# A change to a kernel

A Trainium2 kernel in raw Bass. Each change is traced through the code before it is run; then its result is given, and at the end why.

## The inputs

From the reference program:

~~~python
kernel_name = 'mk_seq_preln_d2_jaxref_r4_53f6dd'
~~~

The reference program's inputs, by name, type and shape:

~~~text
L0_attn_x: float32 [4, 1024, 256]
L0_attn_ln_w: float32 [256]
L0_attn_ln_b: float32 [256]
L0_attn_Wi: float32 [64, 256]
L0_attn_bi: float32 [64]
L0_attn_Wf: float32 [64, 256]
L0_attn_bf: float32 [64]
L0_attn_Wz: float32 [64, 256]
L0_attn_bz: float32 [64]
L0_attn_Wo: float32 [64, 256]
L0_attn_bo: float32 [64]
L0_attn_Wp: float32 [256, 64]
L0_attn_bp: float32 [256]
L0_ffn_w12: float32 [8, 1024, 256]
L0_ffn_w3: float32 [8, 256, 512]
L0_ffn_gate_w: float32 [8, 256]
L1_attn_Q: float32 [64, 256, 16]
L1_attn_K: float32 [64, 256, 16]
L1_attn_V: float32 [64, 256, 16]
L1_attn_W: float32 [256, 64, 16]
L1_ffn_gate_w: bfloat16 [32, 256]
L1_ffn_bias: float32 [32]
L1_ffn_W1: bfloat16 [32, 256, 128]
L1_ffn_W3: bfloat16 [32, 256, 128]
L1_ffn_W2: bfloat16 [32, 128, 256]
L1_ffn_sw1: bfloat16 [128, 256]
L1_ffn_sw3: bfloat16 [128, 256]
L1_ffn_sw2: bfloat16 [256, 128]
~~~

## The kernel

This version passes the check below. Parts that the changes do not touch are left out, as marked.

~~~python
from contextlib import ExitStack
import concourse.bass as bass
from concourse import mybir
F32 = mybir.dt.float32
F32R = mybir.dt.float32r
BF16 = mybir.dt.bfloat16
I32 = mybir.dt.int32
U32 = mybir.dt.uint32
ALU = mybir.AluOpType
ACT = mybir.ActivationFunctionType
AX_X = mybir.AxisListType.X
P = 128
# ... lines 13 to 31 left out
def network(nc, x_in, a_params, w12T, w3T, gate0T, wqkT, wvT, woT, swT, bias1, ewT, out):
    B, S, D = x_in.shape
# ... lines 34 to 45 left out
    GT = G * P
    NG = T // GT
# ... lines 48 to 53 left out
    QT = S // P
# ... lines 55 to 69 left out
    with ExitStack() as ctx:
# ... lines 71 to 521 left out
        GP = 2 * S // GT
        LO_DVE = 6
        @block.sync
        def _(sp):
            for c in range(NG):
                sp.dma_start(X[:, c * G:(c + 1) * G, :], x_tiles[:, c * G:(c + 1) * G, :]).then_inc(s_x[c], 16)
                if c == GP - 1:
# ... lines 529 to 540 left out
            for g in range(GP):
# ... lines 542 to 550 left out
            for g in range(GP, NG):
# ... lines 552 to 691 left out
        def _(pool):
# ... lines 693 to 722 left out
            def low_weights(k, e):
                pool.wait_ge(s_wh, (1 - k) * E0 + (e + 1))
                cols = slice(e * 2 * H0, (e + 1) * 2 * H0)
                pool.tensor_tensor(b_w12l[:, k, cols], b_w12T[:, k, cols], b_w12h[k][:, cols].bitcast(F32), ALU.subtract).then_inc(s_wpl, 1)
# ... lines 727 to 737 left out
            for e in range(LO_DVE, E0):
                low_weights(0, e)
# ... lines 740 to 842 left out
                    add_rows(i * EBUF + (q + EBUF), i * (EBUF // 2) + (EBUF // 2 + q // 2), q)
        @block.scalar
        def _(act):
            st = Steps(act, s_act)
            act.wait_ge(s_aw, 16)
            for h in range(2):
                st.done(act.activation(a_wpT[h], a_wpT[h], ACT.Copy, scale=0.5))
            st.done(act.activation(a_hbo[:, :], a_bias[:, 3:4], ACT.Copy, scale=0.5))
            st.sync()
            act.sem_inc(s_we, 1)
            def make_rows(p, g):
                if p == 0 and g == 0:
                    act.wait_ge(s_stat, 1)
                if p == 1 and g == 0:
                    act.wait_ge(s_stat, 2)
                if p * GP + g >= 2:
                    act.wait_ge(s_atp, p * GP + (g - 1))
                for q in range(G):
                    n = g * G + q
                    act.activation(a_rows[g % 2][:, q, :], tile_of(p * (2 * QT), n), ACT.Identity, bias=a_shift[p][:, n:n + 1],
                                   scale=a_rstd[p][:, n:n + 1]).then_inc(s_axn, 1)
            def take_gate_xT(p, g):
                act.wait_ge(s_atp, p * GP + (g + 1))
                if p == 1:
                    act.wait_ge(s_agate, 8)
                for k in range(KD):
                    act.activation(a_xT[:, k, g * GT:(g + 1) * GT], PS[:, 6 - 2 * (g % 2) * (1 - p) + k, :], ACT.Identity,
                                   bias=a_lnb[:, k:k + 1], scale=a_lnw[:, k:k + 1]).then_inc(s_axT, 1)
            def take_gates(p, *halves):
                for n in halves:
                    g, c = n // 2, n % 2
                    act.wait_ge(s_agate, p * 8 + (n + 1))
                    dst = (a_lf[p], a_li[p], a_z, a_o)[g]
                    fn = (ACT.Identity, ACT.Identity, ACT.Tanh, ACT.Tanh)[g]
                    act.activation(dst[:, c * 512:(c + 1) * 512], PS[:, n % (4, 2)[p], :], fn,
                                   bias=a_hbo[:, 0:1] if g == 3 else a_bias[:, g:g + 1], scale=0.5 if g == 3 else 1.0).then_inc(s_agev, 1)
            def scan_exps(p, n):
                act.wait_ge(s_ascan, p * 3 + (n + 1))
                m = (a_fs, a_is, a_c[p])[n]
                act.activation(m[:, :], m[:, :], (ACT.Exp, ACT.Exp, ACT.Tanh)[n]).then_inc(s_aexp, 1)
            def take_xT(g):
                act.wait_ge(s_btp, g + 1)
                act.activation(b_xT[g % 2][:, :, :].rearrange("p k t -> p (k t)"),
                               PS[:, 6:8, :].rearrange("p a n -> p (a n)"), ACT.Copy).then_inc(s_bxT, 1)
            def router_exp(g):
                act.wait_ge(s_bgap, g + 1)
                act.activation(b_ex[:, :], b_gap[:, :], ACT.Exp).then_inc(s_bex, 1)
            def high_weights(k, half):
                act.wait_ge(s_bw, 16 * E0 * KD)
                for e in range(half * E0 // 2, (half + 1) * E0 // 2):
                    cols = slice(e * 2 * H0, (e + 1) * 2 * H0)
                    act.activation(b_w12h[k][:, cols], b_w12T[:, k, cols], ACT.Copy).then_inc(s_wh, 1)
            make_rows(0, 0)
            make_rows(0, 1)
            for g in range(GP):
                take_gate_xT(0, g)
                if g + 2 < GP:
                    make_rows(0, g + 2)
            take_gates(0, *range(6))
            scan_exps(0, 0)
            take_gates(0, 6)
            scan_exps(0, 1)
            take_gates(0, 7)
            make_rows(1, 0)
            make_rows(1, 1)
            scan_exps(0, 2)
            take_gate_xT(1, 0)
            make_rows(1, 2)
            take_gate_xT(1, 1)
            make_rows(1, 3)
            take_gate_xT(1, 2)
            take_gate_xT(1, 3)
            take_gates(1, 0, 1, 2, 3)
            take_xT(0)
            scan_exps(1, 0)
            scan_exps(1, 1)
            act.wait_ge(s_ah, 1)
            take_gates(1, 4, 5)
            router_exp(0)
            take_gates(1, 6, 7)
            scan_exps(1, 2)
            take_xT(1)
            for g in range(1, NG):
                if g + 1 < NG:
                    take_xT(g + 1)
                router_exp(g)
                if g in (GP - 1, GP):
                    high_weights(1, g + 1 - GP)
                if g == NG - 2:
                    act.wait_ge(s_bxn, NT)
                    act.wait_ge(s_xs, 16 * (NG + 1))
                if g >= NG - 2:
                    high_weights(0, g + 2 - NG)
            act.wait_ge(s_bplan, 1)
            empty_tails(act, range(E0 // 2, E0))
            def take_rows(n, j):
                act.wait_ge(s_btt, n + 3)
                act.activation(b_tT[0][:, j, :, :].rearrange("p k t -> p (k t)"), PS[:, 4, 0:D], ACT.Copy).then_inc(s_btT, 1)
            def tanh_half(n, j):
                act.wait_ge(s_bh1, n + 1)
                act.activation(b_sg[:, j, :], PS[:, 2 * j, :], ACT.Tanh, scale=0.5).then_inc(s_bsg, 1)
            def take_hidden(n, j):
                act.wait_ge(s_bht, n + 1)
                act.activation(b_hT[:, j, :, :].rearrange("p k t -> p (k t)"), PS[:, 5, :], ACT.Copy).then_inc(s_bhT, 1)
            def take_y(n, r):
                act.wait_ge(s_by, n + 1)
                act.wait_ge(s_btk, n + 3)
                if not (isinstance(n, int) and n < BY):
                    act.wait_ge(s_bst, n * 16 - 16 * (BY - 1))
                act.sem_inc(s_pass, 1)
                act.activation(b_y[:, r, :], PS[:, 6 + r % 2, 0:D], ACT.Identity, bias=zeros[:, 0:1],
                               scale=b_wt[:, r:r + 1]).then_inc(s_bye, 1)
            def tile_step(n, r):
                tanh_half(n, r % 2)
                take_hidden(n - 1, 1 - r % 2)
                if not (isinstance(n, int) and n == TILES0 - 1):
                    take_rows(n + 1, 1 - r % 2)
                take_y(n - 1, (r - 1) % BY)
            take_rows(0, 0)
            tanh_half(0, 0)
            take_rows(1, 1)
            for n in range(1, BY + 1):
                tile_step(n, n % BY)
                if n <= ZERO_PARTS:
                    part = T // ZERO_PARTS
                    act.dma_start(acc[0][(n - 1) * part:n * part, :].rearrange("(q p) d -> p q d", p=P),
                                  zeros[:, :].rearrange("p (a d) -> p a d", a=1).broadcast_to([P, part // P, D])).then_inc(s_dax, 16)
            with act.Fori(0, TILES0 // BY - 2) as i:
                for r in range(1, BY + 1):
                    tile_step(i * BY + (BY + r), r % BY)
            for n in range((TILES0 // BY - 1) * BY + 1, TILES0):
                tile_step(n, n % BY)
            take_hidden(TILES0 - 1, (TILES0 - 1) % 2)
            take_y(TILES0 - 1, (TILES0 - 1) % BY)
            finish_stage(act, 1)
            for m in c_q2 + c_k2:
                st.done(act.activation(m[DQ:P, :], zeros[DQ:P, 0:1].broadcast_to([P - DQ, S]), ACT.Copy))
            st.sync()
            act.wait_ge(s_cset, 1)
            act.sem_inc(s_cset, 1)
            def high_qk(H, nth, h):
                act.wait_ge(s_cw[h], nth * 16 + 16)
                act.activation(c_st[h][0][:, :, :], c_stf[h][:, :, :], ACT.Copy).then_inc(s_wh, 1)
            def high_v(a):
                act.wait_ge(s_gwv, 32)
                cols = slice(a * 512, (a + 1) * 512)
                act.activation(c_wv[0][:, :, cols], c_wvf[:, :, cols], ACT.Copy).then_inc(s_wh, 1)
            def make_xn(batch, g):
                act.wait_ge(s_stat, g + 3 if isinstance(batch, int) and batch == 0 else 5)
                if g == 0 and not (isinstance(batch, int) and batch <= 1):
                    act.wait_ge(s_dxs, batch * 32 - 32)
                    act.sem_inc(s_pass, 1)
                for q in range(G):
                    t = batch * QT + (g * G + q)
                    act.activation(xn[g][:, q, :], tile_of(t, 0), ACT.Identity, bias=shifts[:, bass.ds(t, 1)],
                                   scale=rstds[:, bass.ds(t, 1)]).then_inc(s_cxn, 1)
            def rows_of(b, g, n):
                act.wait_ge(s_stat, b + 5)
                if not (isinstance(g, int) and g < 2):
                    act.wait_ge(s_scat[n], g * (8 * G * K1) + (SCAT0 - 8 * n * G * K1))
                act.sem_inc(s_pass, 1)
                for q in range(G):
                    t = g * G + q
                    act.activation(r_rows[n][:, q, 0:D], tile_of(t, 0), ACT.Identity, bias=shifts[:, bass.ds(t, 1)],
                                   scale=rstds[:, bass.ds(t, 1)]).then_inc(s_dxn, 1)
            def last_rows(n):
                act.wait_ge(s_stat, B + (5 + n))
                act.wait_ge(s_scat[n], (NG - 2 + n) * (8 * G * K1) + (SCAT0 - 8 * n * G * K1))
                act.sem_inc(s_pass, 1)
# ... lines 1012 to 1015 left out
            def take_xT(batch, g, table):
                for k in range(KD):
                    act.wait_ge(s_ctp, batch * (KD * S // GT) + (g * KD + k + 1))
                    act.activation(c_xT[0][:, k, g * GT:(g + 1) * GT], PS[:, 2 + table[f"X{g * KD + k}"][0], :], ACT.Copy).then_inc(s_cxh, 1)
# ... lines 1020 to 1066 left out
            def head_exps(b, hp, h, nxt, route, tables):
# ... lines 1068 to 1081 left out
                if fetch:
                    take_xT(b + 1, 0, table)
# ... lines 1084 to 1090 left out
                if fetch:
                    take_xT(b + 1, 1, table)
# ... lines 1093 to 1097 left out
                for n, a in enumerate(ROUTE_AT * route):
                    if hd == a:
                        rows_of(b, b * 2 + (n - 2), n)
# ... lines 1101 to 1138 left out
            take_xT(0, 0, first_turns())
# ... lines 1140 to 1145 left out
            take_xT(0, 1, first_turns())
# ... lines 1147 to 1235 left out
        def _(dve):
            st = Steps(dve, s_dve)
            st.done(dve.memset(a_m[:, 0:1], 0.0))
            def x_statistics(p):
                for n in range(2 * QT):
                    if n % G == 0:
                        dve.wait_ge(s_x[p * GP + n // G], 16)
# ... lines 1243 to 1297 left out
                collect_moments(dve, st, p * (2 * QT), 2 * QT, a_stat, a_mv)
                all_rstds(dve, st, p * (2 * QT), 2 * QT)
            def low_weights(k, e):
                dve.wait_ge(s_wh, (1 - k) * E0 + (e + 1))
                cols = slice(e * 2 * H0, (e + 1) * 2 * H0)
                dve.tensor_tensor(b_w12l[:, k, cols], b_w12T[:, k, cols], b_w12h[k][:, cols].bitcast(F32), ALU.subtract).then_inc(s_wdl, 1)
            def rows_of(g):
                if g >= RBUF:
                    dve.wait_ge(s_bxnf, g - RBUF + 1)
                apply_norm(dve, g * G, b_rows[g % RBUF][:, :, 0:D], s_bxn)
            idx = b_idx[:, :, 0].rearrange("p (g k) -> p g k", g=G)
            def choose_pair(g):
                n = g % RBUF
                dve.wait_ge(s_bsc, g + 1)
                st.done(dve.tensor_copy(b_s8[:, :, :].rearrange("p g e -> p (g e)"), PS[:, 2 + g % 2, 0:G * E0]))
                st.sync()
                dve.memset(rtmp[:, :], 0.0)
                for q in range(G):
                    st.done(dve.max(b_top[:, q, :], b_s8[:, q, :]))
                st.sync()
                dve.memset(rtmp[:, :], 0.0)
                for q in range(G):
                    st.done(dve.max_index(b_ix[:, q, :], b_top[:, q, :], b_s8[:, q, :]))
                st.done(dve.tensor_tensor(b_gap[:, :], b_top[:, :, 1], b_top[:, :, 0], ALU.subtract))
                st.sync()
                dve.sem_inc(s_bgap, 1)
                st.done(dve.tensor_copy(idx, b_ix[:, :, 0:K0]))
                st.sync()
                st.done(dve.tensor_tensor(b_oh[:, :, :, :].rearrange("p g k e -> p (g k) e"),
                                          iota[:, 0:E0].rearrange("p (a e) -> p a e", a=1).broadcast_to([P, G * K0, E0]),
                                          b_idx[:, :, :].broadcast_to([P, G * K0, E0]), ALU.is_equal))
                st.done(dve.tensor_copy(b_rows[n][:, :, FIRST:FIRST + 1], idx[:, :, 0:1]))
                st.done(dve.tensor_copy(b_rows[n][:, :, TOK:TOK + 1].bitcast(U32), tokens[:, g * G:(g + 1) * G, :]))
                st.sync()
                st.done(dve.tensor_tensor(b_ohs[:, :, :], b_oh[:, :, 0, :], b_oh[:, :, 1, :], ALU.add))
                st.sync()
                dve.sem_inc(s_boh, 1)
            def place_pair(g):
                n = g % RBUF
                st.done(dve.tensor_reduce(b_gsum[:, :], b_ohs[:, :, :].rearrange("p g e -> p e g"), AX_X, ALU.add))
                dve.wait_ge(s_bex, g + 1)
                st.done(dve.tensor_scalar(b_den[:, :], b_ex[:, :], 1.0, None, ALU.add))
                st.sync()
                st.done(dve.reciprocal(b_den[:, :], b_den[:, :]))
                st.sync()
                st.done(dve.tensor_tensor(b_rows[n][:, :, SECOND], b_den[:, :], b_ex[:, :], ALU.mult))
                st.sync()
                st.done(dve.tensor_tensor(b_rows[n][:, :, GAP], b_den[:, :], b_rows[n][:, :, SECOND], ALU.subtract))
                dve.wait_ge(s_bpre, g + 1)
                pre = PS[:, 2 + g % 2, 256:256 + G * E0].rearrange("p (g e) -> p g e", g=G)
                for k in range(K0):
                    st.done(dve.tensor_tensor(b_tmp[:, :, k, :], b_oh[:, :, k, :], pre, ALU.mult))
                st.sync()
                dve.sem_inc(s_bpr, 1)
                st.done(dve.tensor_tensor(b_sum[:, :], b_sum[:, :], b_gsum[:, :], ALU.add))
                st.done(dve.tensor_reduce(b_pos[:, :, :].rearrange("p g k -> p (g k)"),
                                          b_tmp[:, :, :, :].rearrange("p g k e -> p (g k) e"), AX_X, ALU.add))
                st.sync()
                st.done(dve.scalar_tensor_tensor(b_slot[n][:, :, :], idx, float(REGION), b_pos[:, :, :], ALU.mult, ALU.add))
                st.sync()
                dve.sem_inc(s_bslot, 1)
            st.done(dve.memset(b_sum[:, :], 0.0))
            x_statistics(0)
            x_statistics(1)
            scan_states(0)
            scan_cells(0)
            make_h(0)
            add_projections(0, range(2 * QT))
            pair_moments(0)
            rows_of(0)
            rows_of(1)
            scan_states(1)
            choose_pair(0)
            place_pair(0)
            scan_cells(1)
            rows_of(2)
            make_h(1)
            rows_of(3)
            choose_pair(1)
            place_pair(1)
# ... lines 1378 to 1387 stand in the diff
                place_pair(g)
                if g < NG - 1:
                    low_weights(1, 2 * (g + 1 - GP))
                if g + 2 < NG:
                    rows_of(g + 2)
            dve.sem_inc(s_boh, 1)
            dve.wait_ge(s_bpre, NG + 1)
            st.done(dve.tensor_copy(b_cnt[:, :], PS[:, 0, 0:E0]))
            st.sync()
            st.done(dve.tensor_scalar(b_nti[:, :], b_cnt[:, :], float(P - 1), None, ALU.add))
            st.done(dve.scalar_tensor_tensor(b_zrow[:, :], iota[:, 0:E0], float(REGION), b_cnt[:, :], ALU.mult, ALU.add))
            st.sync()
            st.done(dve.tensor_copy(b_zrowi[:, :], b_zrow[:, :]))
            st.sync()
            dve.sem_inc(s_bplan, 1)
            st.done(dve.tensor_scalar(b_nti[:, :], b_nti[:, :], P.bit_length() - 1, None, ALU.logical_shift_right))
            st.sync()
            st.done(dve.tensor_copy(b_nt[:, :], b_nti[:, :]))
            st.sync()
            st.done(dve.tensor_tensor_scan(b_end[:, :], ones[:, 0:E0], b_nt[:, :], 0.0, ALU.mult, ALU.add))
            st.sync()
            tiles = iota[:, 0:TILES0]
            st.done(dve.memset(b_te[:, :], 0.0))
            st.done(dve.memset(b_ts[:, :], 0.0))
            for e in range(E0 - 1):
                st.sync()
                st.done(dve.tensor_scalar(b_tt[:, :], tiles, b_end[:, e:e + 1], b_end[:, e:e + 1], ALU.is_ge, ALU.mult))
                st.done(dve.scalar_tensor_tensor(b_te[:, :], tiles, b_end[:, e:e + 1], b_te[:, :], ALU.is_ge, ALU.add))
                st.sync()
                st.done(dve.tensor_tensor(b_ts[:, :], b_ts[:, :], b_tt[:, :], ALU.max))
            st.sync()
            st.done(dve.tensor_copy(b_tei[:, :], b_te[:, :]))
            st.done(dve.tensor_tensor(b_tt[:, :], tiles, b_ts[:, :], ALU.subtract))
            st.sync()
            st.done(dve.tensor_scalar(b_tt[:, :], b_tt[:, :], float(P), None, ALU.mult))
            st.sync()
            st.done(dve.scalar_tensor_tensor(b_tt[:, :], b_te[:, :], float(REGION), b_tt[:, :], ALU.mult, ALU.add))
            st.sync()
            st.done(dve.tensor_scalar(b_ts[:, :], tiles, b_end[:, E0 - 1:E0], None, ALU.is_lt))
            st.done(dve.tensor_scalar(b_tt[:, :], b_tt[:, :], b_zrow[:, E0 - 1:E0], None, ALU.subtract))
            st.sync()
            st.done(dve.tensor_tensor(b_tt[:, :], b_tt[:, :], b_ts[:, :], ALU.mult))
            st.sync()
            st.done(dve.tensor_scalar(b_rowi[:, :], b_tt[:, :], b_zrow[:, E0 - 1:E0], None, ALU.add))
            st.sync()
            dve.sem_inc(s_bplan, 1)
            def low_rows(n, j):
                dve.wait_ge(s_btT, n + 1)
                dve.tensor_tensor(b_tT[1][:, j, :, :].rearrange("p k t -> p (k t)"), PS[:, 4, 0:D],
                                  b_tT[0][:, j, :, :].rearrange("p k t -> p (k t)").bitcast(F32), ALU.subtract).then_inc(s_btl, 1)
            def tile_step(n, r):
                j = r % 2
                dve.wait_ge(s_bsg, n + 1)
                st.done(dve.scalar_tensor_tensor(b_hid[:, j, :], b_sg[:, j, :], 1.0, PS[:, 2 * j, :], ALU.add, ALU.mult))
                st.sync()
                dve.wait_ge(s_bh2, n + 1)
                dve.scalar_tensor_tensor(b_hid[:, j, :], b_hid[:, j, :], 0.5, PS[:, 2 * j + 1, :], ALU.mult,
                                         ALU.mult).then_inc(s_bhid, 1)
                if not (isinstance(n, int) and n == TILES0 - 1):
                    low_rows(n + 1, 1 - j)
                if not (isinstance(n, int) and n < BY):
                    dve.wait_ge(s_bst, n * 16 - 16 * (BY - 1))
                    dve.sem_inc(s_pass, 1)
                st.done(dve.tensor_copy(b_tok[:, r:r + 1], b_xt[:, j, TOK:TOK + 1].bitcast(U32)))
                st.done(dve.tensor_scalar(b_wt[:, r:r + 1], b_xt[:, j, FIRST:FIRST + 1], b_te[:, bass.ds(n, 1)], b_xt[:, j, GAP:GAP + 1],
                                          ALU.is_equal, ALU.mult))
                st.sync()
                dve.tensor_tensor(b_wt[:, r:r + 1], b_wt[:, r:r + 1], b_xt[:, j, SECOND:SECOND + 1], ALU.add).then_inc(s_btk, 1)
            for e in range(LO_DVE):
                low_weights(0, e)
            low_rows(0, 0)
            for n in range(BY):
                tile_step(n, n)
            with dve.Fori(0, TILES0 // BY - 2) as i:
                st.loop(i, TILES0 // BY - 2, 3 * BY)
                for r in range(BY):
                    tile_step(i * BY + (r + BY), r)
                st.end()
            for n in range((TILES0 // BY - 1) * BY, TILES0):
                tile_step(n, n % BY)
# ... lines 1468 to 1850 left out
                    x = X[:, g * G:(g + 1) * G, :].rearrange("p q d -> p (q d)")
                    if ready is None:
                        st.done(dve.tensor_tensor(x, x, sums[:, g * G:(g + 1) * G, :].rearrange("p q d -> p (q d)"), ALU.add))
                    else:
                        if g == 0:
                            st.sync()
                            dve.sem_inc(s_pass, 1)
                        dve.tensor_tensor(x, x, sums[:, g * G:(g + 1) * G, :].rearrange("p q d -> p (q d)"), ALU.add).then_inc(s_x4, 1)
        @block.tensor
        def _(pe):
            pe.wait_ge(s_const, 1)
            pe.wait_ge(s_we, 1)
            def gate_transposes(p, g):
                pe.wait_ge(s_axn, p * (GP * G) + G * (g + 1))
                if p * GP + g >= 2:
                    pe.wait_ge(s_axT, (p * GP + (g - 1 + p)) * KD)
                transpose_group(pe, 6 - 2 * (g % 2) * (1 - p), a_rows[g % 2]).then_inc(s_atp, 1)
            def gates(p, *halves):
                pe.wait_ge(s_axT, (p * GP + GP) * KD)
                for n in halves:
                    g, c, banks = n // 2, n % 2, (4, 2)[p]
                    if n >= banks:
                        pe.wait_ge(s_agev, p * 8 + (n - banks + 1))
                    elif p:
                        pe.wait_ge(s_agev, 8)
                    for b in range(2):
                        for k in range(KD):
                            ins = pe.matmul(PS[b * N:(b + 1) * N, n % banks, :], a_wT[:, k, g, :],
                                            a_xT[:, k, b * S + c * 512:b * S + (c + 1) * 512],
                                            start=(k == 0), stop=(k == KD - 1))
                    ins.then_inc(s_agate, 1)
            def projections(p, tiles):
                pe.wait_ge(s_ah, p + 1)
                for n in tiles:
                    b, t = n // QT, n % QT
                    if n >= 2 or p:
                        pe.wait_ge(s_x1, p * (2 * QT) + (n - 1))
                    else:
                        pe.wait_ge(s_axT, GP * KD)
                    pe.matmul(PS[:, 4 + n % 2, 0:D], a_h[p][:, t * P:(t + 1) * P], a_wpT[b], start=True, stop=True).then_inc(s_ay, 1)
            def router_transposes(g):
                pe.wait_ge(s_bxn, g * G + G)
                if g:
                    pe.wait_ge(s_bxT, g)
                transpose_group(pe, 6, b_rows[g % RBUF]).then_inc(s_btp, 1)
            def router_scores(g):
                pe.wait_ge(s_bxT, g + 1)
                if g >= 2:
                    pe.wait_ge(s_bpr, g - 1)
                else:
                    pe.wait_ge(s_agev, 8)
                for q in range(G):
                    for k in range(KD):
                        ins = pe.matmul(PS[:, 2 + g % 2, q * E0:(q + 1) * E0], b_xT[g % 2][:, k, q * P:(q + 1) * P], b_gwT[:, k, :],
                                        start=(k == 0), stop=(k == KD - 1))
                ins.then_inc(s_bsc, 1)
            def count_before(g):
                pe.wait_ge(s_boh, g + 1)
                for q in range(G):
                    dst = PS[:, 2 + g % 2, 256 + q * E0:256 + (q + 1) * E0]
                    pe.matmul(dst, onesb[:, :], b_sum[:, :], start=True, stop=False)
                    for r in range(q):
                        pe.matmul(dst, onesb[:, :], b_ohs[:, r, :], start=False, stop=False)
                    ins = pe.matmul(dst, tri[:, :], b_ohs[:, q, :], start=False, stop=True)
                ins.then_inc(s_bpre, 1)
            for g in range(GP):
                gate_transposes(0, g)
            gates(0, *range(8))
            gate_transposes(1, 0)
            for g in range(GP):
                projections(0, range(g * 4, g * 4 + 4))
                if g + 1 < GP:
                    gate_transposes(1, g + 1)
            gates(1, 0, 1, 2, 3)
            pe.wait_ge(s_gwv, 16)
            router_transposes(0)
            router_scores(0)
            gates(1, 4, 5)
            count_before(0)
            gates(1, 6, 7)
# ... lines 1931 to 1943 stand in the diff
            pe.sem_inc(s_btt, 2)
            pe.sem_inc(s_bhid, 2)
            pe.sem_inc(s_bye, 2)
            pe.sem_inc(s_btk, 2)
            def expert_of(n):
                return pe.value_load(b_tei[0:1, bass.ds(n, 1)], min_val=0, max_val=E0 - 1)
            def transpose_rows(n, half, j):
                pe.wait_ge(s_bin[j], half * 16 + 16)
                if not (isinstance(n, int) and n == 0):
                    pe.wait_ge(s_btl, n)
                for k in range(KD):
                    ins = pe.transpose(PS[:, 4, k * P:(k + 1) * P], b_xt[:, j, k * P:(k + 1) * P], ident[:, :])
                ins.then_inc(s_btt, 1)
            def hidden(n, j, c, e):
                if c == 0:
                    pe.wait_ge(s_btl, n + 1)
                    pe.wait_ge(s_bhid, n + 1)
                    pe.sem_inc(s_pass, 1)
                cols = bass.ds(e * (2 * H0) + c * H0, H0)
                for k in range(KD):
                    pe.matmul(PS[:, 2 * j + c, :], b_tT[0][:, j, k, :], b_w12h[k][:, cols], start=(k == 0), stop=False)
                    pe.matmul(PS[:, 2 * j + c, :], b_tT[0][:, j, k, :], b_w12l[:, k, cols], start=False, stop=False)
                    ins = pe.matmul(PS[:, 2 * j + c, :], b_tT[1][:, j, k, :], b_w12h[k][:, cols], start=False, stop=(k == KD - 1))
                ins.then_inc((s_bh1, s_bh2)[c], 1)
            def transpose_hidden(n, j):
                pe.wait_ge(s_bhid, n + 3)
                for k in range(KH):
                    ins = pe.transpose(PS[:, 5, k * P:(k + 1) * P], b_hid[:, j, k * P:(k + 1) * P], ident[:, :])
                ins.then_inc(s_bht, 1)
            def second_layer(n, j, e):
                pe.wait_ge(s_bhT, n + 1)
                pe.wait_ge(s_bye, n + 1)
                pe.sem_inc(s_pass, 1)
                for k in range(KH):
                    ins = pe.matmul(PS[:, 6 + j, 0:D], b_hT[:, j, k, :], b_w3T[:, k, bass.ds(e * D, D)],
                                    start=(k == 0), stop=(k == KH - 1))
                ins.then_inc(s_by, 1)
            transpose_rows(0, 0, 0)
            pe.wait_ge(s_wdl, E0 + LO_DVE)
            pe.wait_ge(s_wpl, E0 - LO_DVE)
            pe.wait_ge(s_bw3, 16 * KH)
            e = expert_of(0)
            for c in range(2):
                hidden(0, 0, c, e)
            transpose_rows(1, 0, 1)
            def tile_products(n, half, j):
                e = expert_of(n)
                hidden(n, j, 0, e)
                transpose_hidden(n - 1, 1 - j)
                hidden(n, j, 1, e)
                if half:
                    transpose_rows(n + 1, *half, 1 - j)
                second_layer(n - 1, 1 - j, expert_of(n - 1))
            LOOPS = (TILES0 - 2) // 2
            with pe.Fori(0, LOOPS) as i:
                for j in (1, 0):
                    tile_products(i * 2 + (2 - j), (i + 1,), j)
            for n in range(LOOPS * 2 + 1, TILES0):
                tile_products(n, ((n + 1) // 2,) if n + 1 < TILES0 else (), n % 2)
            last = TILES0 - 1
            transpose_hidden(last, last % 2)
            second_layer(last, last % 2, expert_of(last))
            finish_stage(pe, 1)
            pe.sem_inc(s_cPu, 2 * ROUND)
            pe.sem_inc(s_cPa, 2 * ROUND)
            pe.sem_inc(s_cP, STB)
            pe.sem_inc(s_cyn, 2 * NC2)
            pe.sem_inc(s_cD, 2)
            pe.sem_inc(s_cz, QT)
            for r in range(2):
                pe.sem_inc(s_turn[r], 1)
            parts = ((0, 0), (1, 0), (0, 1))
            def transpose_x(batch, g, table):
                pe.wait_ge(s_cxn, batch * QT + (g + 1) * G)
                for k in range(KD):
                    r, turn = table[f"X{g * KD + k}"]
                    pe.wait_ge(s_turn[r], turn)
                    for q in range(G):
                        ins = pe.transpose(PS[:, 2 + r, q * P:(q + 1) * P], xn[g][:, q, k * P:(k + 1) * P], ident[:, :])
                    ins.then_inc(s_ctp, 1)
# ... lines 2024 to 2145 left out
            def head_products(b, hp, h, nxt, route, tables):
# ... lines 2147 to 2158 left out
                def projections(*steps):
                    for n in steps * more:
                        project(H + 2, pair + 1, h, n)
# ... lines 2162 to 2184 left out
                else:
                    projections(0)
# ... lines 2187 to 2189 left out
                    projections(1)
                    if h == 1:
                        z_units(2, 3)
                    projections(2)
# ... lines 2194 to 2202 left out
                if fetch:
                    transpose_x(b + 1, 1, table)
                    projections(0, 1, 2)
# ... lines 2206 to 2215 left out
                projections(3, 4)
                maxima_ahead(0)
                projections(5)
# ... lines 2219 to 2459 left out
~~~

## The check

Each version is built for the chip and then run in the instruction-level simulator with its race detector on. The run must end, and the outputs must be finite and agree with the reference within bounds. A version can fail by a data race, a semaphore race, a deadlock, NaN or inf, wrong values, a read of memory that it has not written, or a refusal by the build. The simulator fills memory that was never written with NaN and refuses most reads of bytes that still belong to an earlier tile.

## Change 1, to the kernel above

~~~diff
--- before.py
+++ after.py
@@ -1378,10 +1378,14 @@
             add_projections(1, range(QT))
             choose_pair(2)
             place_pair(2)
+            choose_pair(GP - 1)
+            place_pair(GP - 1)
             add_projections(1, range(QT, 2 * QT))
             pair_moments(1)
-            rows_of(4)
-            for g in range(GP - 1, NG):
+            rows_of(GP)
+            rows_of(GP + 1)
+            low_weights(1, 0)
+            for g in range(GP, NG):
                 choose_pair(g)
                 if g >= GP:
                     low_weights(1, 2 * (g - GP) + 1)
@@ -1931,13 +1935,17 @@
             router_transposes(1)
             router_scores(1)
             for g in range(1, NG):
+                if g == GP - 1:
+                    count_before(g)
+                    projections(1, range(QT, 2 * QT))
                 if g + 1 < NG:
                     router_transposes(g + 1)
-                count_before(g)
+                if g != GP - 1:
+                    count_before(g)
                 if g + 1 < NG:
                     router_scores(g + 1)
-                if g <= 2:
-                    projections(1, range((g - 1) * QT, g * QT))
+                if g == 1:
+                    projections(1, range(QT))
             pe.wait_ge(s_boh, NG + 1)
             pe.matmul(PS[:, 0, 0:E0], onesb[:, :], b_sum[:, :], start=True, stop=True).then_inc(s_bpre, 1)
             pe.wait_ge(s_bplan, 2)
~~~

### Trace

1. The diff, hunk by hunk.
 - Vector, first part: `choose_pair(GP - 1)` and `place_pair(GP - 1)` are put after `place_pair(2)`, ahead of `add_projections(1, range(QT, 2 * QT))` and `pair_moments(1)`. They touch s_bsc, s_bgap, s_boh, s_bex, s_bpre, s_bpr, s_bslot and PSUM bank 2 + g % 2.
 - Vector, second part: `rows_of(4)` becomes `rows_of(GP)`, then `rows_of(GP + 1)` and `low_weights(1, 0)` follow, and the loop starts at GP. These touch b_rows, s_bxn, b_w12l and s_wdl.
 - Tensor: at g == GP - 1, `count_before(g)` and `projections(1, range(QT, 2 * QT))` go ahead of `router_transposes(g + 1)`. At g == 2 the projections disappear. Banks 2 to 6, s_bpre, s_ay and s_btp are involved.
 - Scalar: nothing changes.

2. The sizes. `c * 512` for c in 0, 1 over a scan of S gives S = 1024, so QT = 8. The passing code's `projections(0, range(g * 4, g * 4 + 4))` for g in range(GP) covers 2 * QT = 16 tiles, so GP = 4. GP = 2 * S // GT then gives GT = 512 and G = 4. NG is larger than GP: `high_weights` runs at g = GP - 1 and GP, and again at the last two groups. The value of NG does not matter below.

3. Is any Vector work lost or doubled? Before, the trip g = 3 ran choose 3, place 3, `low_weights(1, 0)` and `rows_of(5)`. After, choose 3 and place 3 stand earlier, `rows_of(5)` follows `rows_of(4)`, and `low_weights(1, 0)` follows that. The loop from 4 runs `low_weights(1, 1)` and so on as before. Every call occurs once, so the s_wdl and s_bxn totals are unchanged. This closes.

4. Is any Tensor work lost? New order from g = 1:
 - g = 1: T2 (transposes), C1 (count), S2 (scores), projections 0 to 7.
 - g = 2: T3, C2, S3.
 - g = 3: C3, projections 8 to 15, T4, S4.
 - g = 4: T5, C4, S5, and so on.
 Each call occurs once, and projections 0 to 15 are all there. The totals close.

5. Does bank use collide? C3 writes `PS[:, 2 + g % 2, 256 + ...]`, bank 3, after the wait `s_boh >= 4`. Choose 3 raises that after its copy from bank 3 has finished through `st.sync()`. Projections use banks 4 and 5, transposes bank 6. S4 writes bank 2 after `pe.wait_ge(s_bpr, g - 1)` with value 3, raised by place 2 after its reads of bank 2. No overlap appears.

6. Can choose 3 start at its new place? It waits `s_bsc >= 4`, which S3 raises. S3 needs `s_bxT >= 4` and `s_bpr >= 2`. The latter comes from place 1, earlier on the Vector queue. The former comes from Scalar `take_xT(3)`, run in its trip g = 2, which needs `s_btp >= 4` from T3. T3 waits `s_bxn >= 3 * 4 + 4 = 16`, and `rows_of(0)` to `rows_of(3)` precede choose 1. So S3 issues and choose 3 proceeds, raising s_bgap to 4 and s_boh to 4. C3 then runs and raises s_bpre to 4.

7. Can place 3 finish? It has `dve.wait_ge(s_bex, g + 1)`, that is s_bex >= 4. The increments come from `router_exp(g)`, `then_inc(s_bex, 1)`, one per group, so the fourth is `router_exp(3)`. On Scalar the loop reads:
 `if g + 1 < NG: take_xT(g + 1)` then `router_exp(g)`.
 In trip g = 3, `take_xT(4)` therefore comes before `router_exp(3)`. The Trainium skill states that ScalarE's queue is strict FIFO, and a wait on that stream holds back what follows it.

8. What does `take_xT(4)` need? `act.wait_ge(s_btp, g + 1)` is s_btp >= 5. Each `router_transposes` raises it by 1; T0 to T3 give 4, so T4 is required. T4 starts with `pe.wait_ge(s_bxn, g * G + G)` = 20.

9. Who brings s_bxn to 20? `rows_of(g)` calls `apply_norm(dve, g * G, ..., s_bxn)`. The body of `apply_norm` is left out, but the Scalar wait `s_bxn >= NT` and the wait of 4 per group fit one increment per tile: rows 0 to 3 give 16, and rows 4 brings 20. In the changed Vector order `rows_of(GP)` comes after `place_pair(GP - 1)`, which is stopped at s_bex >= 4. Is there an earlier call for group 4? The printed order shows rows 0, 1, 2, 3 and then none before place 3. In the old order `rows_of(4)` preceded `choose_pair(3)`, so the same Scalar order was harmless there.

10. The cycle is then: Vector place 3 waits for `router_exp(3)`; Scalar is held at `take_xT(4)` on s_btp >= 5; Tensor T4 waits for s_bxn >= 20; Vector `rows_of(4)` stands behind place 3. None of the four can move. The earlier groups escape: place 2 needs `router_exp(2)` behind `take_xT(3)`, and rows 3 was already written.

11. A second look at Tensor, in case T4 is not reached at all. Projections 8 to 15 wait `s_x1 >= 16 + n - 1`. For n = 8 and 9 the values are 23 and 24, within what the first `add_projections(1, range(QT))` plausibly gives. For n = 10 it is 25, which on that counting needs tile 8 from the second add_projections, also behind place 3. The body of `add_projections` is left out, so this second loop is only likely. Either way Tensor does not pass T4 and the ring of step 10 holds.

12. Weighing. Work totals and banks close. The wait ring does not depend on timing: each member stands in program order on its own engine and each wait has one printed source. No race was found ahead of it. The forecast is that the run stops with Vector in `place_pair(3)`, Scalar in `take_xT(4)` and Tensor in the projections or T4, a deadlock.

Verdict before the run: it deadlocks (chance of passing: 3 in 100).

### Result

The version deadlocked.

~~~text
DeadlockException: Deadlock detected!
simulate(): machine quiescent with 47 timeline(s) still parked — deadlock:
  core 0 I-11748: parked on SemWait { wait: SyncWait { sync_type: semaphore, id: 142, ant_name: Some("b_gap_exp_ready"), wait_mode: sem_ge_imm, wait_value: Some(4), wait_reg: None }, receive_overhead_ns: 7 }
  core 0 I-17859: parked on SemWait { wait: SyncWait { sync_type: semaphore, id: 130, ant_name: Some("x1_ready"), wait_mode: sem_ge_imm, wait_value: Some(25), wait_reg: None }, receive_overhead_ns: 29 }
[cut]
~~~

## Trying a fix

Step 10 found this ring: `b_gap_exp_ready` at 4 is the wait of `place_pair(3)`. `x1_ready` at 25 is Tensor's n = 10, 16 + 9. T4 stands behind it, so moving `rows_of(GP)` up cannot suffice; with the other engines' order kept, `router_exp(3)` must precede `take_xT(4)`. The list is cut.

~~~diff
--- before.py
+++ after.py
@@ -924,7 +924,10 @@
             take_xT(1)
             for g in range(1, NG):
+                if g == GP - 1:
+                    router_exp(g)
                 if g + 1 < NG:
                     take_xT(g + 1)
-                router_exp(g)
+                if g != GP - 1:
+                    router_exp(g)
                 if g in (GP - 1, GP):
                     high_weights(1, g + 1 - GP)
~~~

`router_exp(3)` then needs only `choose_pair(3)`, whose scores already have `take_xT(3)`. C3 precedes the projections, so `place_pair(3)` can end, followed by the second `add_projections`, T4 and `take_xT(4)`. Each call still occurs once, and b_ex is rewritten only after `place_pair(2)` has read it. `low_weights(1, 0)` follows `rows_of(GP)`, so `high_weights(1, 0)` can reach it. The left-out Pool code and norm helpers remain the main risk, a modest one. Chance of passing: 88 in 100.

The patched version passed the check.

The run confirms that calling `router_exp(3)` before `take_xT(4)` ends the stop, with the left-out Pool code and norm helpers no obstacle; the patched version was not run on a chip. It cures the fault and keeps all the moved work. It gives up only `take_xT(4)` ahead of `router_exp(3)`. Another place is Vector: keep `choose_pair(GP - 1)` early and put `place_pair(GP - 1)` after `rows_of(GP)`, untested and with part of the change lost.

## Why change 1 failed

The rule is that a wait holds back the later instructions of its own engine, whether or not they need what it waits for. It follows from the code's in-order engine streams and semaphores; a chip would hang too (not run). In the starting kernel `rows_of(4)` and the second `add_projections` preceded `place_pair(3)`, so `take_xT(4)` could finish ahead of `router_exp(3)`.

The trace in hindsight. The forecast was right. Steps 7 to 10 decided it. Step 11 rested on the left-out body of `add_projections` and called its stop "only likely"; the parked wait for `x1_ready` settles that doubt: Tensor stood in the projections and never issued the fifth transposes. So the ring that the run met closes through Tensor's wait for `x1_ready` and the second `add_projections`, as in step 11. Step 10, which the try credits with the ring, names the `s_bxn` wait of T4, which Tensor had not reached; its Vector and Scalar members are right. Step 12 goes too far in saying that each wait has one printed source: the increments of `s_bxn` and `s_x1` stand in left-out bodies. Step 9 inferred one s_bxn increment per tile, `apply_norm` being left out; the failing run does not test it. Step 2's G = 4 and GP = 4 agree with the reported values. One detail is false: step 5 gives the transposes bank 6 alone, and step 1 stops at bank 6, but `take_xT` reads `PS[:, 6:8, :]`, so they fill banks 6 and 7. Nothing else in these steps uses bank 7, so the finding of no overlap and the verdict stand, and the patched version passed with the same banks.

To carry over. When work on one engine is moved ahead of other work there, follow each engine that answers its waits: check which waits stand before the answering increment in that engine's order, and whether they need the work now left behind, directly or through a further engine.
